# A change to a kernel

A Trainium2 kernel in raw Bass. Each change is traced through the code before it is run; then its result is given, and at the end why.

## The inputs

From the reference program:

~~~python
kernel_name = 'mk_cond_seq_d2_seqx_r2_1227d1'
~~~

The reference program's inputs, by name, type and shape:

~~~text
x: float32 [16, 512, 512]
condB_t: float32 [16]
itok_B_0_7: int32 [16]
L0_cond_W1: float32 [128, 512]
L0_cond_b1: float32 [512]
L0_cond_W2: float32 [512, 512]
L0_cond_b2: float32 [512]
L0_cond_Wsc: float32 [512, 512]
L0_cond_bsc: float32 [512]
L0_cond_Wsh: float32 [512, 512]
L0_cond_bsh: float32 [512]
L0_cond_gamma: float32 [512, 512]
L0_cond_beta: float32 [512, 512]
L0_cond_W_in: float32 [512, 512]
L0_cond_b_in: float32 [512]
L0_cond_W_out: float32 [512, 512]
L0_cond_b_out: float32 [512]
L1_cond_Wi: float32 [8, 512, 2048]
L1_cond_bi: float32 [8, 2048]
L1_cond_Wo: float32 [8, 2048, 512]
L1_cond_bo: float32 [8, 512]
L1_cond_gamma: float32 [8, 512]
L1_cond_beta: float32 [8, 512]
~~~

## The kernel

This version passes the check below. Parts that the changes do not touch are left out, as marked.

~~~python
from contextlib import ExitStack
import numpy as np
import concourse.bass as bass
from concourse import mybir
P = 128
F32 = mybir.dt.float32
F32R = mybir.dt.float32r
I32 = mybir.dt.int32
ACT = mybir.ActivationFunctionType
ALU = mybir.AluOpType
AXIS_X = mybir.AxisListType.X
B, S, D = 16, 512, 512
EMB = 128
EXPERTS, HID = 8, 2048
DC = D // P
ST = S // P
HT = HID // P
STEPS = B * HT
FIRST_PAIR = 2
LAG = 2
LAST = 5
EPS_A = 1e-5
EPS_B = 1e-12
B1, BIN, BOUT = (i * DC for i in range(3))
# ... lines 25 to 27 left out
ROUND = float(3 << 22)
PI_BELOW = 3.1415925
X_STATS, X_TOTALS, X_CENTRE, X_AFFINE, X_SILU, X_SPLIT, W_IN = range(7)
A_TOTALS, A_CENTRE, A_AFFINE, A_SILU, A_SPLIT, W_OUT, BO = range(7, 14)
STAGE_AT = {X_STATS: (-3,), X_TOTALS: (-1,), X_CENTRE: (-1,), X_AFFINE: (0,), X_SILU: (0,),
            X_SPLIT: (1,), W_IN: (2, 3, 4, 5),
            A_TOTALS: (7,), A_CENTRE: (8,), A_AFFINE: (9,), A_SILU: (9,), A_SPLIT: (10,),
            W_OUT: (11, 12, 13, 14), BO: (15,)}
STAGE_AT_1 = STAGE_AT | {X_STATS: (), X_TOTALS: (4,), X_CENTRE: (4,), X_AFFINE: (5,),
                         X_SILU: (5,), X_SPLIT: (6,), W_IN: (7, 7, 8, 8), A_TOTALS: (10,),
                         A_CENTRE: (10,), A_AFFINE: (11,), A_SILU: (11,), A_SPLIT: (12,),
                         W_OUT: (13, 13, 14, 14)}
STATS_FIRST = 1
BO_FIRST = 1
R_EVAC, R_STATS, R_CENTRE, R_OUT = 2, 6, 11, 12
TURN_AT = {2: (0, 1), 3: (1, 6), 4: (6, 11), 5: (11, 16)}
BLOCK = 32
QUADS = [(h, s) for h in range(P // BLOCK) for s in range(P // BLOCK)]
def turn_of(b, which):
    return 2 * b + which
def splits_before(turn):
    return (DC - 1) * min(turn, 2) + DC * max(turn - 2, 0)
def splits_of(b, which, c):
    return splits_before(turn_of(b, which)) + (c if b == 0 else c + 1)
def block_a_due(k, stage):
    for b in range(1, B):
        for m, at in enumerate((STAGE_AT_1 if b == 1 else STAGE_AT)[stage]):
            if k == HT * (b - 1) + at:
                yield b, m
def last_norm_due(k, at):
    b, rest = divmod(k - at, HT)
    if rest == 0 and 0 <= b - 1 < B - 1:
        yield b - 1
def const_columns():
    half = EMB // 2
    step = np.float32(-np.log(10000.0) / (half - 1))
    freq = np.exp((np.arange(half, dtype=np.float32) * step).astype(np.float64)).astype(np.float32)
    turns = np.repeat(np.float32([0.0, 0.25]), half)
    radians = np.repeat(np.float32([0.0, np.pi / 2]), half)
    return np.stack([np.concatenate([freq, freq]), turns, radians], axis=1).astype(np.float32)
def build(nc, xT, itok, head, W1, W2, cond_w, bias_rows, affine, W_in, W_out,
          expert_w, expert_bi, expert_rows, mv_dram, y):
    ctx = ExitStack()
    with ctx:
        def sb(name, shape, dt=F32):
            return ctx.enter_context(nc.sbuf_tensor(name, shape, dt))
        def ps(name):
            return ctx.enter_context(nc.psum_tensor(name, [P, 512], F32))
        def sem(name):
            return ctx.enter_context(nc.semaphore(name))
# ... lines 78 to 80 left out
        x_sb = [sb(f"x{n}", [P, DC, S]) for n in range(2)]
        work = sb("work", [P, DC, S])
# ... lines 83 to 86 left out
        NSTAGE = 3
        stage = sb("stage", [P, NSTAGE, 2, 2, 512])
        NWI, NWO = 2, 3
# ... lines 90 to 94 left out
        NG = 3
        g_hi = sb("g_hi", [P, NG, S], F32R)
        g_lo = sb("g_lo", [P, NG, S], F32R)
        EXTRA = STEPS - LAST + NG
        def of_k(ring, slots, extra, part):
            def at(k):
                if k < EXTRA:
                    return ring[:, k % slots, :]
                return extra[:, 2 * (k - EXTRA) + part, :]
            return at
        g_hi_of, g_lo_of = of_k(g_hi, NG, x2_hi[0], 0), of_k(g_lo, NG, x2_lo[0], 0)
        wo_hi_of, wo_lo_of = of_k(wo_hi, NWO, x2_hi[0], 1), of_k(wo_lo, NWO, x2_lo[0], 1)
        x2_turned = sb("x2_turned", [P, ST, D])
# ... lines 108 to 111 left out
        head_sb = sb("head_sb", [P, B + 3 + 3 * DC])
# ... lines 113 to 116 left out
        m1 = sb("m1", [P, DC, BLOCK])
        m2 = sb("m2", [P, DC, BLOCK])
        cond_sb = sb("cond_sb", [P, DC, 2, BLOCK])
        bn = sb("bn", [P, DC, 6])
        mv = sb("mv", [P, 2, 2])
        mv_all = sb("mv_all", [P, 2, P, 2])
        mean_bn = sb("mean_bn", [P, 2, 6])
        mean_all = sb("mean_all", [P, 4, 2])
# ... lines 125 to 133 left out
        rstd_r = sb("rstd_r", [P, ST])
        w1_raw = g_sb[:, 0, :]
        t_sb, cc, small_sb = head_sb[:, 0:B], head_sb[:, B:B + 3], head_sb[:, B + 3:]
        w2_raw = stage[:, 0].rearrange("p a b n -> p (a b) n")
        def cond_raw(m):
            return stage[:, 1 + m // 2, m % 2].rearrange("p h (c n) -> p (h c) n", n=2 * P)
        b2_row, bcond_row, bin_row = (x_sb[1][0:1, a:b, :].rearrange("p c n -> p (c n)")
                                      for a, b in ((0, 1), (1, 3), (3, 4)))
        ones = rows[0:1, 0, :]
        w_raw = [r_sb, x2_turned]
        out_acc = [ps(f"out_acc{n}") for n in range(ST)]
        hid_ps = [ps(f"hid_ps{n}") for n in range(2)]
        blk_ps = [ps(f"blk_ps{n}") for n in range(2)]
        ld_head, ld_idx, ld_w1, ld_bias = (sem(f"ld_{n}") for n in ("head", "idx", "w1", "bias"))
        ld_w2 = [sem("ld_w2a"), sem("ld_w2b")]
        ld_beta0 = sem("ld_beta0")
        ld_cond = [sem(f"ld_cond{m}") for m in range(DC)]
        ld_first = [sem("ld_first_a"), sem("ld_first_b")]
# ... lines 152 to 161 left out
        s_mm1, s_mm2, s_mmcond = (sem(f"s_mm{n}") for n in ("1", "2", "cond"))
        s_m1, s_m2, s_cond = sem("s_m1"), sem("s_m2"), sem("s_cond")
        s_m1turn = sem("s_m1turn")
        s_pad, s_ones = sem("s_pad"), sem("s_ones")
        s_zero, s_average = sem("s_zero"), sem("s_average")
        s_whi, s_wlo = sem("s_whi"), [sem("s_wlo0"), sem("s_wlo1")]
        s_wlopool = sem("s_wlopool")
        s_avg = sem("s_avg")
        s_dev, s_mean0, s_sq, s_var0 = sem("s_dev"), sem("s_mean0"), sem("s_sq"), sem("s_var0")
        s_half = sem("s_half")
        s_bn = sem("s_bn")
        s_mv = sem("s_mv")
        st_mv = sem("st_mv")
        ld_mv = sem("ld_mv")
# ... lines 176 to 186 left out
        s_bo = sem("s_bo")
# ... lines 188 to 193 left out
        s_turn = sem("s_turn")
        s_r, s_rbn, s_rmv, s_rcen, s_rout = (sem(f"s_r{n}") for n in ("", "bn", "mv", "cen", "out"))
        s_rve, s_rstd = sem("s_rve"), sem("s_rstd")
        ticks = range(STEPS + LAG)
        def mean_var(b, which):
            return mean_all[:, 2 * (b % 2) + which, :]
        def mean(b, which):
            return mean_var(b, which)[:, 0:1]
        def rstd(b, which):
            return rstd_all[:, 2 * (b % 2) + which:2 * (b % 2) + which + 1]
        def block_bank(b, which, m):
            if b:
                return blk_ps[m % 2]
            return cond_bank[m] if which else out_acc[m]
        cond_bank = hid_ps + blk_ps
        stat_bank = [hid_ps[1], blk_ps[1]]
        block = ctx.enter_context(nc.Block())
        @block.sync
        def _(sp):
            def load(dst, src, done):
                sp.dma_start(dst, src).then_inc(done, 16)
            def load_halves(dst, src, done):
                half = DC // 2
                for h in range(2):
                    load(dst[:, h * half:(h + 1) * half, :].rearrange("p c n -> p (c n)"),
                         src[:, h * half * D:(h + 1) * half * D], done[h])
            def load_cond(c):
                load(cond_raw(c).rearrange("p c n -> p (c n)"), cond_w[c], ld_cond[c])
            def load_affine(c):
                load(affine_sb[:, c].rearrange("p a n -> p (a n)"), affine[c], ld_affine[c])
            def load_w_in(c):
                load(w_raw[0][:, c, :], W_in[c * P:(c + 1) * P, :], ld_w_in[c])
            load(head_sb[:, :], head, ld_head)
            load(w1_raw, W1, ld_w1)
            load(x_sb[1][0:1, :, :].rearrange("p c n -> p (c n)"), bias_rows, ld_bias)
            load_halves(x_sb[0], xT[0], ld_first)
            load_halves(w2_raw, W2, ld_w2)
            load(affine_sb[:, 0, 0, :], affine[0, :, 0:S], ld_affine[0])
            load_cond(0)
            load(affine_sb[:, 0, 1, :], affine[0, :, S:2 * S], ld_beta0)
# ... lines 234 to 241 left out
            sp.wait_ge(ld_idx, 16)
            def load_x(b):
                if b >= 2:
                    sp.wait_ge(s_turn, len(QUADS) * (b - 1))
                else:
                    sp.wait_ge(s_blk, DC)
                load(x_sb[b % 2][:, :, :].rearrange("p c n -> p (c n)"), xT[b], ld_x[b % 2])
            def load_pair(p, expert):
                slot = p % NSTAGE
                if p < NSTAGE:
                    if p:
                        sp.wait_ge(s_mmcond, 2 * p)
                    else:
                        sp.wait_ge(s_mm2, 1)
                else:
                    sp.wait_ge(s_wolo, 2 * (p - NSTAGE) + 2)
                src = expert_w[bass.ds(expert, 1), p % (HT // 2)].rearrange("e p n -> p (e n)")
                sp.dma_start(stage[:, slot].rearrange("p a b n -> p (a b n)"), src) \
                  .then_inc(ld_stage[slot], 16)
            def load_bi(b, expert):
                if b >= 2:
                    sp.wait_ge(s_ghi, HT * (b - 1))
                    sp.wait_ge(s_bo, DC * (b - 1))
                sp.dma_start(bi_sb[:, b % 2, :], expert_bi[bass.ds(expert, 1)]
                             .rearrange("e p n -> p (e n)")).then_inc(ld_bi[b % 2], 16)
            def load_rows(b, expert):
                if b >= 1:
                    sp.wait_ge(s_rout, ST * b)
                sp.dma_start(rows[:, :, :].rearrange("p a n -> p (a n)"),
                             expert_rows[bass.ds(expert, 1), :].to_broadcast([P, 2 * D])) \
                  .then_inc(ld_rows, 16)
            def store_y(b):
                sp.wait_ge(s_rout, ST * (b + 1))
                sp.dma_start(y[b].rearrange("(s p) n -> p s n", p=P), r_sb[:, :, :]) \
                  .then_inc(st_y, 16)
# ... lines 277 to 279 left out
            for b in range(B):
                for j in range(per):
                    load_pair(per * b + j, expert)
                    if b == 0 and j == 1:
                        load_x(1)
                    if j == 0 and b >= 1:
                        if b >= 2:
                            store_y(b - 2)
                        load_rows(b - 1, row_expert)
                    if j == 4 and b + 2 < B:
                        load_x(b + 2)
                row_expert = expert
                if b + 1 < B:
# ... lines 293 to 301 left out
        def _(pe):
            def strips(bank, src, w, width, start=False, stop=False):
                for j in range(P // BLOCK):
                    last = pe.matmul(bank[BLOCK * j:BLOCK * (j + 1), 0:width], src, w(j),
                                     start=start, stop=stop)
                return last
            zeros = x2_hi[0][:, 0, :]
            def keep_warm(bank, n):
                for _ in range(n):
                    pe.matmul(bank[:, :], zeros[:, 0:P], zeros, start=True, stop=True)
            def average_of(which, col, src):
                cols = src.shape[1]
                pe.matmul(stat_bank[which][:, col:col + cols], average[:, :], src,
                          start=True, stop=True).then_inc(s_avg, 1)
            def of_w(w):
                split = w.rearrange("p (c j q) -> p j c q", j=P // BLOCK, q=BLOCK)
                return lambda j: split[:, j]
            def of_cond(w):
                return lambda j: w[:, j * 2 * BLOCK:(j + 1) * 2 * BLOCK]
            def scale_shift(c):
                bias = bcond_row[:, 2 * P * c:2 * P * (c + 1)]
                strips(cond_bank[c], ones[:, 0:BLOCK], of_cond(bias), 2 * BLOCK, start=True)
                pe.wait_ge(ld_cond[c], 16)
                for k in range(DC):
                    last = strips(cond_bank[c], m2[:, k, :], of_cond(cond_raw(c)[:, k, :]), 2 * BLOCK,
                                  stop=(k == DC - 1))
                last.then_inc(s_mmcond, 1)
            def b_in_products(m):
                pe.matmul(out_acc[m][:, :], bin_row[:, m * P:(m + 1) * P], ones, start=True, stop=False)
            pe.wait_ge(s_zero, 1)
            keep_warm(hid_ps[0], 7)
            pe.wait_ge(ld_w1, 16)
            pe.wait_ge(s_pad, 1)
            pe.wait_ge(s_sin, 1)
            strips(blk_ps[0], enc_sin[:, :], of_w(w1_raw), P, start=True, stop=True).then_inc(s_mm1, 1)
            keep_warm(hid_ps[0], 3)
            pe.wait_ge(s_ones, 1)
            pe.wait_ge(ld_bias, 16)
            b_in_products(1)
            pe.wait_ge(s_average, 1)
            pe.wait_ge(s_mv, 1)
            average_of(0, 0, mv[:, 0, 0:1])
            keep_warm(hid_ps[0], 1)
            pe.wait_ge(s_sq, 1)
            average_of(0, 1, dev[:, 0, 1:2])
            strips(blk_ps[1], ones[:, 0:BLOCK], of_w(b2_row), P, start=True)
            pe.wait_ge(s_pad, 2)
            pe.wait_ge(s_m1, DC)
            for k in range(DC):
                if k % 2 == 0:
                    pe.wait_ge(ld_w2[k // 2], 16)
                last = strips(blk_ps[1], m1[:, k, :], of_w(w2_raw[:, k, :]), P, stop=(k == DC - 1))
            last.then_inc(s_mm2, 1)
            b_in_products(0)
            pe.wait_ge(s_m2, 1)
            scale_shift(0)
            for m in range(2, DC):
                b_in_products(m)
            def three(dst, w, xs, start=False, stop=False):
                for i, (wp, xp) in enumerate(((0, 0), (0, 1), (1, 0))):
                    last = pe.matmul(dst, w[wp], xs[xp], start=start and i == 0, stop=stop and i == 2)
                return last
            def block_products(b, which, m, c):
                cols = slice(m * P, (m + 1) * P)
                return three(block_bank(b, which, m)[:, :],
                             (w_hi[which][:, c, cols], w_lo[which][:, c, cols]),
                             (h_hi[:, c, :], h_lo[:, c, :]), start=(c == 0), stop=(c == DC - 1))
            def first_products(which, m, c):
                cols = slice(m * P, (m + 1) * P)
                bank = block_bank(0, which, m)[:, :]
                start = which == 1 and c == 0
                if c == 0:
                    if m == 0:
                        pe.wait_ge(ld_w_out if which else ld_w_in[0], 16)
                        pe.wait_ge(s_silu, DC * which + 1)
                    return pe.matmul(bank, w_raw[which][:, 0, cols], work[:, 0, :], start=start, stop=False)
                stop = c == DC - 1
                if m == 0:
                    pe.wait_ge(s_hhi, splits_of(0, which, c))
                    if which and c < DC - 1:
                        pe.wait_ge(s_wlopool, c)
                    else:
                        pe.wait_ge(s_wlo[which], 1 if which else c)
                pe.matmul(bank, w_hi[which][:, c, cols], h_hi[:, c, :], start=False, stop=False)
                pe.matmul(bank, w_lo[which][:, c, cols], h_hi[:, c, :], start=False, stop=False)
                if m == 0:
                    pe.wait_ge(s_hlo, splits_of(0, which, c))
                last = pe.matmul(bank, w_hi[which][:, c, cols], h_lo[:, c, :], start=False, stop=stop)
                if stop:
                    last.then_inc(s_blk, 1)
                return last
            def block_tile(b, which, m):
# ... lines 394 to 402 left out
                for c in range(DC):
                    if m == 0:
                        pe.wait_ge(s_hlo, splits_of(b, which, c))
                    last = block_products(b, which, m, c)
                last.then_inc(s_blk, 1)
            def up(k):
                b, i = divmod(k, HT)
                pe.wait_ge(s_wilo, k + 1)
                if k >= 2:
                    pe.wait_ge(s_ghi, k - 1)
                for c in range(DC):
                    if i == 0:
                        pe.wait_ge(s_x2lo, DC * b + c + 1)
                    last = three(hid_ps[k % 2][:, :], (wi_hi[:, k % NWI, c, :], wi_lo[:, k % NWI, c, :]),
                                 (x2_hi[b % 2][:, c, :], x2_lo[b % 2][:, c, :]),
                                 start=(c == 0), stop=(c == DC - 1))
                last.then_inc(s_up, 1)
            def down(k, tiles=range(ST)):
                b, i = divmod(k, HT)
                pe.wait_ge(s_wolo, k + 1)
                pe.wait_ge(s_glo, k + 1)
                for s in tiles:
# ... lines 425 to 430 left out
                    if i == HT - 1 and s < ST - 1:
                        last.then_inc(s_acc, 1)
                return last
            for c in range(DC):
                for m in range(DC):
                    first_products(0, m, c)
                    if m == 0 and c + 1 < DC:
                        scale_shift(c + 1)
            keep_warm(blk_ps[0], 4)
            pe.wait_ge(s_mv, turn_of(0, 1) + 1)
# ... lines 441 to 460 left out
            for s in range(ST):
                for k in range(STEPS - LAST, STEPS):
                    last = down(k, [s])
            last.then_inc(s_down, LAST)
        @block.scalar
        def _(act):
            def copy(out, in_):
                return act.activation(out, in_, ACT.Copy)
            def load_table(function):
                act.activation(table_use[:, :], cc[:, 0:1], function)
            act.wait_ge(s_enc, 8)
            act.activation(enc_sin[:, 0:B], enc[:, 3, :], ACT.Sin).then_inc(s_sin, 1)
            load_table(ACT.Silu)
            act.wait_ge(ld_head, 16)
            act.wait_ge(s_m1turn, 1)
            for m in range(DC):
                act.activation(m1[:, m, 0:B], m1_raw[:, m, 0:B], ACT.Silu,
                               bias=small_sb[:, B1 + m:B1 + m + 1]).then_inc(s_m1, 1)
            def w_hi_part(n, c):
                act.wait_ge(ld_w_out if n else ld_w_in[c], 16)
                copy(w_hi[n][:, c, :], w_raw[n][:, c, :]).then_inc(s_whi, 1)
            def wi_hi_part(k):
                slot = k // 2 % NSTAGE
                act.wait_ge(ld_stage[slot], 16 * (k // 2 // NSTAGE + 1))
                if k >= NWI:
                    act.wait_ge(s_up, k - NWI + 1)
                copy(wi_hi[:, k % NWI].rearrange("p c n -> p (c n)"), stage[:, slot, k % 2, 0, :]) \
                    .then_inc(s_wihi, 1)
            def wo_hi_part(k):
                slot = k // 2 % NSTAGE
                if NWO <= k < EXTRA:
                    act.wait_ge(s_down, k - NWO + 1)
                copy(wo_hi_of(k), stage[:, slot, k % 2, 1, :]).then_inc(s_wohi, 1)
            def gelu(k):
                b, i = divmod(k, HT)
                if i == 0:
                    act.wait_ge(ld_bi[b % 2], 16 * (b // 2 + 1))
                act.wait_ge(s_up, k + 1)
                if k >= 2:
                    act.wait_ge(s_glo, k - 1)
                act.activation(g_sb[:, k % 2, :], hid_ps[k % 2][:, :], ACT.Gelu,
                               bias=bi_sb[:, b % 2, i:i + 1]).then_inc(s_gelu, 1)
                if NG <= k < EXTRA:
                    act.wait_ge(s_down, k - NG + 1)
                act.activation(g_hi_of(k), hid_ps[k % 2][:, :], ACT.Gelu,
                               bias=bi_sb[:, b % 2, i:i + 1]).then_inc(s_ghi, 1)
            def silu(b, which, c):
                at = work[:, c, :]
                if turn_of(b, which) == 0:
                    act.wait_ge(s_cond, c + 1)
                act.wait_ge(s_aff, DC * turn_of(b, which) + c + 1)
                act.activation(at, at, ACT.Silu, scale=cond_sb[:, c, 0, b:b + 1],
                               bias=cond_sb[:, c, 1, b:b + 1]).then_inc(s_silu, 1)
            def h_hi_part(b, which, c):
                if turn_of(b, which):
                    act.wait_ge(s_blk, DC * turn_of(b, which))
                act.wait_ge(s_silu, DC * turn_of(b, which) + c + 1)
                copy(h_hi[:, c, :], work[:, c, :]).then_inc(s_hhi, 1)
            def a_evac(b, m):
                act.wait_ge(s_blk, DC * turn_of(b, 0) + m + 1)
                act.activation(work[:, m, :], block_bank(b, 0, m)[:, :], ACT.Identity,
                               bias=small_sb[:, BIN + m:BIN + m + 1]).then_inc(s_a, 1)
            def x2_hi_part(b, m):
                if m == 0 and b >= 2:
                    act.wait_ge(s_up, HT * (b - 1))
                act.wait_ge(s_x2, DC * b + m + 1)
                copy(x2_hi[b % 2][:, m, :], x_sb[b % 2][:, m, :]).then_inc(s_x2hi, 1)
            def bo_part(b, m):
                act.wait_ge(s_x2lo, DC * b + m + 1)
                if m == 0:
                    act.wait_ge(ld_bi[b % 2], 16 * (b // 2 + 1))
                xm = x_sb[b % 2][:, m, :]
                act.activation(xm, xm, ACT.Identity, bias=bi_sb[:, b % 2, HT + m:HT + m + 1]) \
                   .then_inc(s_bo, 1)
# ... lines 535 to 580 left out
        def _(dve):
            def lo_part(out, full, hi):
                return dve.tensor_tensor(out, full, hi.bitcast(F32), ALU.subtract)
            def stats(b, which, m):
                turn = turn_of(b, which)
                if (b, which) == (0, 0):
                    dve.wait_ge(ld_first[m // 2], 16)
                elif b == 0:
                    dve.wait_ge(s_blk, m + 1)
                elif which:
                    dve.wait_ge(s_a, DC * (b - 1) + m + 1)
                else:
                    dve.wait_ge(ld_x[b % 2], 16 * ((b + 1) // 2))
                if turn >= 1:
                    dve.wait_ge(s_mv, turn)
                if (b, which) == (0, 1):
                    src = block_bank(0, 0, m)[:, :]
                else:
                    src = (work if which else x_sb[b % 2])[:, m, :]
                dve.bn_stats(bn[:, m, :], src).then_inc(s_bn, 1)
                if m == DC - 1:
                    dve.wait_ge(s_bn, DC * (turn + 1))
                    dve.bn_aggr(mv[:, which, :], bn[:, :, :]).then_inc(s_mv, 1)
            def totals(b, which):
                turn = turn_of(b, which) - 2
                both = mv_all[:, which, :, :]
                dve.wait_ge(ld_mv, 16 * (turn + 1))
                dve.bn_stats(mean_bn[:, which, :], both[:, :, 0]).then_inc(s_mean_bn, 1)
                dve.tensor_reduce(var_sum[:, which:which + 1], both[:, :, 1], AXIS_X, ALU.add) \
                   .then_inc(s_var_sum, 1)
                dve.wait_ge(s_mean_bn, turn + 1)
                dve.bn_aggr(mean_var(b, which), mean_bn[:, which, :]).then_inc(s_mean, 1)
            def first_mean(which):
                bank = stat_bank[which]
                dve.wait_ge(s_avg, 2 * which + 1)
                dve.tensor_tensor(dev[:, which, 0:1], mv[:, which, 0:1], bank[:, 0:1], ALU.subtract) \
                   .then_inc(s_dev, 1)
                dve.tensor_copy(mean(0, which), bank[:, 0:1]).then_inc(s_mean0, 1)
                dve.wait_ge(s_dev, which + 1)
                dve.scalar_tensor_tensor(out=dev[:, which, 1:2], in0=dev[:, which, 0:1],
                                         scalar=dev[:, which, 0:1], in1=mv[:, which, 1:2],
                                         op0=ALU.mult, op1=ALU.add).then_inc(s_sq, 1)
            def first_var(which):
                dve.wait_ge(s_avg, 2 * which + 2)
                dve.tensor_scalar(mean_var(0, which)[:, 1:2], stat_bank[which][:, 1:2], EPS_A, None,
                                  ALU.add).then_inc(s_var0, 1)
            def centre(b, which, c):
                if b == 0:
                    dve.wait_ge(s_mean0, which + 1)
                else:
                    dve.wait_ge(s_mean, turn_of(b, which) - 1)
# ... lines 632 to 637 left out
                else:
                    src = (work if which else x_sb[b % 2])[:, c, :]
                dve.scalar_tensor_tensor(out=work[:, c, :], in0=src,
                                         scalar=mean(b, which),
                                         in1=affine_sb[:, c, 0, :], op0=ALU.subtract, op1=ALU.mult) \
                   .then_inc(s_cen, 1)
            def affine(b, which, c):
                at = work[:, c, :]
                if (b, which, c) == (0, 0, 0):
                    dve.wait_ge(ld_beta0, 16)
                dve.wait_ge(s_stat, turn_of(b, which) + 1)
                dve.wait_ge(s_cen, DC * turn_of(b, which) + c + 1)
                dve.scalar_tensor_tensor(out=at, in0=at, scalar=rstd(b, which),
                                         in1=affine_sb[:, c, 1, :], op0=ALU.mult, op1=ALU.add) \
                   .then_inc(s_aff, 1)
            def h_lo_part(b, which, c):
                dve.wait_ge(s_hhi, splits_of(b, which, c))
                lo_part(h_lo[:, c, :], work[:, c, :], h_hi[:, c, :]).then_inc(s_hlo, 1)
            def x2_evac(b, m):
                dve.wait_ge(s_blk, DC * turn_of(b, 1) + m + 1)
                xm = x_sb[b % 2][:, m, :]
                bank = block_bank(b, 1, m)
                dve.scalar_tensor_tensor(out=xm, in0=bank[:, :],
                                         scalar=small_sb[:, BOUT + m:BOUT + m + 1], in1=xm,
                                         op0=ALU.add, op1=ALU.add).then_inc(s_x2, 1)
            def x2_lo_part(b, m):
                dve.wait_ge(s_x2hi, DC * b + m + 1)
                lo_part(x2_lo[b % 2][:, m, :], x_sb[b % 2][:, m, :], x2_hi[b % 2][:, m, :]) \
                    .then_inc(s_x2lo, 1)
            def turn(b, q):
                h, s = QUADS[q]
                if q == 0:
                    dve.wait_ge(s_bo, DC * (b + 1))
                    if b >= 1:
                        dve.wait_ge(s_r, ST * b)
                quad = lambda t, n: t[BLOCK * n:BLOCK * (n + 1)]
                src = quad(x_sb[b % 2], h).rearrange("p c (t q j) -> p c t q j", q=P // BLOCK, j=BLOCK)
                dst = quad(x2_turned, s).rearrange("p t (c q j) -> p c t q j", q=P // BLOCK, j=BLOCK)
                dve.transpose(dst[:, :, :, h, :], src[:, :, :, s, :]).then_inc(s_turn, 1)
            def gelu_lo_part(k):
                dve.wait_ge(s_ghi, k + 1)
                lo_part(g_lo_of(k), g_sb[:, k % 2, :], g_hi_of(k)).then_inc(s_glo, 1)
            def wi_lo_part(k):
                dve.wait_ge(s_wihi, k + 1)
                lo_part(wi_lo[:, k % NWI].rearrange("p c n -> p (c n)"),
                        stage[:, k // 2 % NSTAGE, k % 2, 0, :],
                        wi_hi[:, k % NWI].rearrange("p c n -> p (c n)")).then_inc(s_wilo, 1)
            def wo_lo_part(k):
                dve.wait_ge(s_wohi, k + 1)
                lo_part(wo_lo_of(k), stage[:, k // 2 % NSTAGE, k % 2, 1, :], wo_hi_of(k)) \
                    .then_inc(s_wolo, 1)
            def r_evac(b, s):
                if b >= 1:
                    dve.wait_ge(st_y, 16 * b)
                dve.wait_ge(s_turn, len(QUADS) * (b + 1))
                if s < ST - 1:
                    dve.wait_ge(s_acc, (ST - 1) * b + s + 1)
                else:
                    dve.wait_ge(s_down, HT * (b + 1))
                dve.tensor_tensor(r_sb[:, s, :], out_acc[s][:, :], x2_turned[:, s, :], ALU.add) \
                   .then_inc(s_r, 1)
            def r_stats(b, s):
                dve.wait_ge(s_r, ST * b + s + 1)
                dve.bn_stats(bn_r[:, s, :], r_sb[:, s, :]).then_inc(s_rbn, 1)
            def r_mean_var(b, s):
                dve.wait_ge(s_rbn, ST * b + s + 1)
                dve.bn_aggr(mv_r[:, s, :], bn_r[:, s, :]).then_inc(s_rmv, 1)
            def r_guard(b, s):
                dve.wait_ge(s_rmv, ST * b + s + 1)
                dve.tensor_scalar(ve_r[:, s:s + 1], mv_r[:, s, 1:2], EPS_B, None, ALU.add).then_inc(s_rve, 1)
            def r_centre(b, s):
                dve.wait_ge(ld_rows, 16 * (b + 1))
                dve.wait_ge(s_rmv, ST * b + s + 1)
                dve.scalar_tensor_tensor(out=r_sb[:, s, :], in0=r_sb[:, s, :],
                                         scalar=mv_r[:, s, 0:1], in1=rows[:, 0, :],
                                         op0=ALU.subtract, op1=ALU.mult).then_inc(s_rcen, 1)
            def r_out(b, s):
                dve.wait_ge(s_rstd, ST * b + s + 1 if b == B - 1 else ST * (b + 1))
                dve.wait_ge(s_rcen, ST * b + s + 1)
                dve.scalar_tensor_tensor(out=r_sb[:, s, :], in0=r_sb[:, s, :],
                                         scalar=rstd_r[:, s:s + 1], in1=rows[:, 1, :],
                                         op0=ALU.mult, op1=ALU.add).then_inc(s_rout, 1)
# ... lines 720 to 737 left out
            def w_lo_part(n, c, his):
                dve.wait_ge(s_whi, his)
                lo_part(w_lo[n][:, c, :], w_raw[n][:, c, :], w_hi[n][:, c, :]).then_inc(s_wlo[n], 1)
            def cond_turn(c):
                dve.wait_ge(s_mmcond, c + 1)
                dve.transpose(cond_sb[:, c].rearrange("p k r -> p (k r)"), cond_bank[c][:, 0:2 * BLOCK]) \
                   .then_inc(s_cond, 1)
# ... lines 745 to 750 left out
            dve.wait_ge(s_mm2, 1)
            dve.transpose(m2[:, :, :].rearrange("p c r -> p (c r)"), blk_ps[1][:, 0:P]).then_inc(s_m2, 1)
            centre(0, 0, 0)
            cond_turn(0)
# ... lines 755 to 792 left out
            x2_lo_part(0, DC - 1)
            wo_lo_part(0)
            wo_lo_part(1)
            w_lo_part(1, 0, 8)
            w_lo_part(0, 0, 8)
            for k in ticks:
                for b in last_norm_due(k, R_EVAC):
                    for s in range(ST):
# ... lines 801 to 815 left out
                if k == STATS_FIRST:
                    for m in range(DC):
                        stats(1, 0, m)
                for which, (totals_at, centre_at, affine_at, split_at) in enumerate(
                        ((X_TOTALS, X_CENTRE, X_AFFINE, X_SPLIT), (A_TOTALS, A_CENTRE, A_AFFINE, A_SPLIT))):
                    for b, _ in block_a_due(k, totals_at):
                        totals(b, which)
# ... lines 823 to 826 left out
                                stage_of(b, which, c)
                for b, m in block_a_due(k, W_IN):
                    stats(b, 1, m)
                if 0 <= k < STEPS and k % HT in TURN_AT:
                    for q in range(*TURN_AT[k % HT]):
                        turn(k // HT, q)
                for stage_at, stages in ((R_STATS, (r_stats, r_mean_var)),
                                         (R_CENTRE, (r_centre,)), (R_OUT, (r_out,))):
# ... lines 835 to 846 left out
        def _(pool):
            def spread(b, which):
                turn = turn_of(b, which) - 2
                pool.wait_ge(s_mv, turn_of(b, which) + 1)
                pool.dma_start(mv_dram[turn].rearrange("(p a) -> p a", a=2), mv[:, which, :]) \
                    .then_inc(st_mv, 16)
                pool.wait_ge(st_mv, 16 * (turn + 1))
                pool.dma_start(mv_all[:, which, :, :].rearrange("p a n -> p (a n)"),
                               mv_dram[turn:turn + 1, :].to_broadcast([P, 2 * P])) \
                    .then_inc(ld_mv, 16)
            def power(b, which, ve):
                pool.tensor_tensor(rstd(b, which), ve, minus_half[:, 0:1], ALU.pow).then_inc(s_stat, 1)
            def first_rstd(which):
                pool.wait_ge(s_var0, which + 1)
                power(0, which, mean_var(0, which)[:, 1:2])
            def norm_rstd(b, which):
                turn = turn_of(b, which) - 2
                pool.wait_ge(s_var_sum, turn + 1)
                pool.tensor_scalar(var_part[:, 0:1], var_sum[:, which:which + 1], 1.0 / P, EPS_A,
                                   ALU.mult, ALU.add).then_inc(s_ve, 1)
                pool.wait_ge(s_mean, turn + 1)
                pool.wait_ge(s_ve, turn + 1)
                pool.tensor_tensor(var_part[:, 1:2], var_part[:, 0:1], mean_var(b, which)[:, 1:2],
                                   ALU.add).then_inc(s_ve2, 1)
                pool.wait_ge(s_ve2, turn + 1)
                power(b, which, var_part[:, 1:2])
            def norm_stats(b, which):
                spread(b, which)
                norm_rstd(b, which)
            def row_rstd(b, s, n):
                pool.wait_ge(s_rve, ST * b + s + n)
                pool.tensor_tensor(rstd_r[:, s:s + n], ve_r[:, s:s + n], minus_half[:, 0:n], ALU.pow) \
                    .then_inc(s_rstd, n)
            def row_stats(b):
                pool.wait_ge(s_rmv, ST * (b + 1))
                pool.tensor_scalar(ve_r[:, :], mv_r[:, :, 1], 1.0, EPS_B, ALU.mult, ALU.add) \
                    .then_inc(s_rve, ST)
                row_rstd(b, 0, ST)
            pool.memset(x2_hi[0][:, 0, :].bitcast(F32), 0.0).then_inc(s_zero, 1)
            pool.memset(enc_sin[:, B:], 0.0).then_inc(s_pad, 1)
            pool.memset(m1[:, :, B:], 0.0).then_inc(s_pad, 1)
            pool.memset(ones, 1.0).then_inc(s_ones, 1)
            pool.wait_ge(s_half, 1)
            first_rstd(0)
            for c in range(1, DC - 1):
                pool.wait_ge(s_whi, DC - 1 + c)
                pool.tensor_tensor(w_lo[1][:, c, :], w_raw[1][:, c, :], w_hi[1][:, c, :].bitcast(F32),
                                   ALU.subtract).then_inc(s_wlopool, 1)
            first_rstd(1)
            norm_stats(1, 0)
            for k in ticks:
                for b, _ in block_a_due(k, X_STATS):
                    norm_stats(b, 0)
                for b, m in block_a_due(k, W_IN):
                    if m == DC - 1:
                        norm_stats(b, 1)
                for b in last_norm_due(k, R_STATS):
                    row_stats(b)
            for s in range(ST):
                row_rstd(B - 1, s, 1)
def pack_experts(Wi, Wo):
    wi = Wi.reshape(EXPERTS, DC, P, HT, P).transpose(0, 3, 2, 1, 4).reshape(EXPERTS, HT, P, D)
    wo = Wo.reshape(EXPERTS, HT, P, D)
    both = np.concatenate([wi, wo], axis=3).reshape(EXPERTS, HT // 2, 2, P, 2 * D)
    return np.ascontiguousarray(both.transpose(0, 1, 3, 2, 4).reshape(EXPERTS, HT // 2, P, 4 * D))
def kernel(**inputs):
# ... lines 913 to 915 left out
    A = {name[8:]: value for name, value in a.items() if name.startswith("L0_cond_")}
    E = {name[8:]: value for name, value in a.items() if name.startswith("L1_cond_")}
    def columns(v):
        return v.reshape(-1, P).T
    def chunks(w):
        return w.reshape(DC, P, D).transpose(1, 0, 2).reshape(P, DC * D)
    arrays = {
# ... lines 923 to 927 left out
        "cond_w": np.stack([A["Wsc"], A["Wsh"]]).reshape(2, DC, P, DC, P // BLOCK, BLOCK)
                    .transpose(3, 2, 1, 4, 0, 5).reshape(DC, P, 2 * DC * P),
        "bias_rows": np.concatenate([A["b2"], np.stack([A["bsc"], A["bsh"]])
                                     .reshape(2, DC, P // BLOCK, BLOCK).transpose(1, 2, 0, 3).reshape(-1),
                                     A["b_in"]]).reshape(1, -1),
        "affine": np.stack([A["gamma"].T, A["beta"].T]).reshape(2, DC, P, S).transpose(1, 2, 0, 3)
                    .reshape(DC, P, 2 * S),
        "W_in": A["W_in"], "W_out": chunks(A["W_out"]),
# ... lines 936 to 942 left out
    args = {name[3:]: nc.dram_tensor(name, value.shape, mybir.dt.from_np(value.dtype),
                                     kind="ExternalInput").ap() for name, value in arrays.items()}
    args["y"] = nc.dram_tensor("out_y", (B, S, D), F32, kind="ExternalOutput").ap()
    args["mv_dram"] = nc.dram_tensor("mv_dram", (2 * B, 2 * P), F32, kind="Internal").ap()
# ... lines 947 to 950 left out
~~~

## The check

Each version is built for the chip and then run in the instruction-level simulator with its race detector on. The run must end, and the outputs must be finite and agree with the reference within bounds. A version can fail by a data race, a semaphore race, a deadlock, NaN or inf, wrong values, a read of memory that it has not written, or a refusal by the build. The simulator fills memory that was never written with NaN and refuses most reads of bytes that still belong to an earlier tile. The race detector takes semaphore waits and drains, with what follows from them, as order. Queue order serves between TensorE's matmuls and transposes, except in the row-tile case below; on another engine it does not order a compute instruction's write after an earlier compute instruction's read, whatever the distance. It also counts as data races, when nothing orders them, two engines on one PSUM bank and 32-partition quadrant, reads included; two matmuls from different row tiles of one tiling mode into one bank and quadrant; and two Pool instructions in which different Q7 cores both read or both write the same 16 partitions, the cores being counted from each operand's start partition. A wait on an engine's compute instruction covers its earlier compute instructions. Most reads of SBUF or PSUM bytes last written under another tensor's name are refused, padding included.

## Change 1, to the kernel above

~~~diff
--- before.py
+++ after.py
@@ -33,7 +33,7 @@
             X_SPLIT: (1,), W_IN: (2, 3, 4, 5),
             A_TOTALS: (7,), A_CENTRE: (8,), A_AFFINE: (9,), A_SILU: (9,), A_SPLIT: (10,),
             W_OUT: (11, 12, 13, 14), BO: (15,)}
-STAGE_AT_1 = STAGE_AT | {X_STATS: (), X_TOTALS: (4,), X_CENTRE: (4,), X_AFFINE: (5,),
+STAGE_AT_1 = STAGE_AT | {X_STATS: (), X_TOTALS: (3,), X_CENTRE: (3,), X_AFFINE: (4,),
                          X_SILU: (5,), X_SPLIT: (6,), W_IN: (7, 7, 8, 8), A_TOTALS: (10,),
                          A_CENTRE: (10,), A_AFFINE: (11,), A_SILU: (11,), A_SPLIT: (12,),
                          W_OUT: (13, 13, 14, 14)}
@@ -41,6 +41,7 @@
 BO_FIRST = 1
 R_EVAC, R_STATS, R_CENTRE, R_OUT = 2, 6, 11, 12
 TURN_AT = {2: (0, 1), 3: (1, 6), 4: (6, 11), 5: (11, 16)}
+TURN_AT_0 = {2: (0, 3), 5: (3, 5), 7: (5, 9), 8: (9, 13), 9: (13, 16)}
 BLOCK = 32
 QUADS = [(h, s) for h in range(P // BLOCK) for s in range(P // BLOCK)]
 def turn_of(b, which):
@@ -118,6 +119,7 @@
         m2 = sb("m2", [P, DC, BLOCK])
         cond_sb = sb("cond_sb", [P, DC, 2, BLOCK])
         bn = sb("bn", [P, DC, 6])
+        mean_less = sb("mean_less", [P, DC])
         mv = sb("mv", [P, 2, 2])
         mv_all = sb("mv_all", [P, 2, P, 2])
         mean_bn = sb("mean_bn", [P, 2, 6])
@@ -134,11 +136,11 @@
         rstd_r = sb("rstd_r", [P, ST])
         w1_raw = g_sb[:, 0, :]
         t_sb, cc, small_sb = head_sb[:, 0:B], head_sb[:, B:B + 3], head_sb[:, B + 3:]
+        b_in = small_sb[:, BIN:BIN + DC]
         w2_raw = stage[:, 0].rearrange("p a b n -> p (a b) n")
         def cond_raw(m):
             return stage[:, 1 + m // 2, m % 2].rearrange("p h (c n) -> p (h c) n", n=2 * P)
-        b2_row, bcond_row, bin_row = (x_sb[1][0:1, a:b, :].rearrange("p c n -> p (c n)")
-                                      for a, b in ((0, 1), (1, 3), (3, 4)))
+        b2_row, bcond_row = (x_sb[1][0:1, a:b, :].rearrange("p c n -> p (c n)") for a, b in ((0, 1), (1, 3)))
         ones = rows[0:1, 0, :]
         w_raw = [r_sb, x2_turned]
         out_acc = [ps(f"out_acc{n}") for n in range(ST)]
@@ -169,7 +171,7 @@
         s_avg = sem("s_avg")
         s_dev, s_mean0, s_sq, s_var0 = sem("s_dev"), sem("s_mean0"), sem("s_sq"), sem("s_var0")
         s_half = sem("s_half")
-        s_bn = sem("s_bn")
+        s_bn, s_bnbias = sem("s_bn"), sem("s_bnbias")
         s_mv = sem("s_mv")
         st_mv = sem("st_mv")
         ld_mv = sem("ld_mv")
@@ -207,27 +209,24 @@
             return cond_bank[m] if which else out_acc[m]
         cond_bank = hid_ps + blk_ps
         stat_bank = [hid_ps[1], blk_ps[1]]
+        HALF = DC // 2 * S
+        def half(t, h):
+            return t[:, h * (DC // 2):(h + 1) * (DC // 2), :].rearrange("p c n -> p (c n)")
         block = ctx.enter_context(nc.Block())
         @block.sync
         def _(sp):
             def load(dst, src, done):
                 sp.dma_start(dst, src).then_inc(done, 16)
-            def load_halves(dst, src, done):
-                half = DC // 2
-                for h in range(2):
-                    load(dst[:, h * half:(h + 1) * half, :].rearrange("p c n -> p (c n)"),
-                         src[:, h * half * D:(h + 1) * half * D], done[h])
             def load_cond(c):
                 load(cond_raw(c).rearrange("p c n -> p (c n)"), cond_w[c], ld_cond[c])
             def load_affine(c):
                 load(affine_sb[:, c].rearrange("p a n -> p (a n)"), affine[c], ld_affine[c])
             def load_w_in(c):
                 load(w_raw[0][:, c, :], W_in[c * P:(c + 1) * P, :], ld_w_in[c])
-            load(head_sb[:, :], head, ld_head)
             load(w1_raw, W1, ld_w1)
-            load(x_sb[1][0:1, :, :].rearrange("p c n -> p (c n)"), bias_rows, ld_bias)
-            load_halves(x_sb[0], xT[0], ld_first)
-            load_halves(w2_raw, W2, ld_w2)
+            for h in range(2):
+                load(half(x_sb[0], h), xT[0, :, h * HALF:(h + 1) * HALF], ld_first[h])
+            load(half(w2_raw, 1), W2[:, HALF:2 * HALF], ld_w2[1])
             load(affine_sb[:, 0, 0, :], affine[0, :, 0:S], ld_affine[0])
             load_cond(0)
             load(affine_sb[:, 0, 1, :], affine[0, :, S:2 * S], ld_beta0)
@@ -280,13 +279,13 @@
             for b in range(B):
                 for j in range(per):
                     load_pair(per * b + j, expert)
-                    if b == 0 and j == 1:
-                        load_x(1)
+                    if b == 0 and j in (1, 7):
+                        load_x(1 + j // 7)
                     if j == 0 and b >= 1:
                         if b >= 2:
                             store_y(b - 2)
                         load_rows(b - 1, row_expert)
-                    if j == 4 and b + 2 < B:
+                    if j == 4 and 1 <= b and b + 2 < B:
                         load_x(b + 2)
                 row_expert = expert
                 if b + 1 < B:
@@ -326,37 +325,35 @@
                     last = strips(cond_bank[c], m2[:, k, :], of_cond(cond_raw(c)[:, k, :]), 2 * BLOCK,
                                   stop=(k == DC - 1))
                 last.then_inc(s_mmcond, 1)
-            def b_in_products(m):
-                pe.matmul(out_acc[m][:, :], bin_row[:, m * P:(m + 1) * P], ones, start=True, stop=False)
             pe.wait_ge(s_zero, 1)
             keep_warm(hid_ps[0], 7)
             pe.wait_ge(ld_w1, 16)
             pe.wait_ge(s_pad, 1)
             pe.wait_ge(s_sin, 1)
             strips(blk_ps[0], enc_sin[:, :], of_w(w1_raw), P, start=True, stop=True).then_inc(s_mm1, 1)
-            keep_warm(hid_ps[0], 3)
             pe.wait_ge(s_ones, 1)
             pe.wait_ge(ld_bias, 16)
-            b_in_products(1)
+            strips(blk_ps[1], ones[:, 0:BLOCK], of_w(b2_row), P, start=True)
+            keep_warm(hid_ps[0], 10)
+            def w2_half(h):
+                pe.wait_ge(ld_w2[h], 16)
+                for k in range(h * (DC // 2), (h + 1) * (DC // 2)):
+                    last = strips(blk_ps[1], m1[:, k, :], of_w(w2_raw[:, k, :]), P, stop=(k == DC - 1))
+                return last
+            pe.wait_ge(s_pad, 2)
+            pe.wait_ge(s_m1, DC)
+            w2_half(0)
+            keep_warm(hid_ps[0], 3)
             pe.wait_ge(s_average, 1)
             pe.wait_ge(s_mv, 1)
             average_of(0, 0, mv[:, 0, 0:1])
-            keep_warm(hid_ps[0], 1)
+            w2_half(1).then_inc(s_mm2, 1)
             pe.wait_ge(s_sq, 1)
             average_of(0, 1, dev[:, 0, 1:2])
-            strips(blk_ps[1], ones[:, 0:BLOCK], of_w(b2_row), P, start=True)
-            pe.wait_ge(s_pad, 2)
-            pe.wait_ge(s_m1, DC)
-            for k in range(DC):
-                if k % 2 == 0:
-                    pe.wait_ge(ld_w2[k // 2], 16)
-                last = strips(blk_ps[1], m1[:, k, :], of_w(w2_raw[:, k, :]), P, stop=(k == DC - 1))
-            last.then_inc(s_mm2, 1)
-            b_in_products(0)
+            keep_warm(hid_ps[0], 4)
             pe.wait_ge(s_m2, 1)
             scale_shift(0)
-            for m in range(2, DC):
-                b_in_products(m)
+            keep_warm(blk_ps[1], 7)
             def three(dst, w, xs, start=False, stop=False):
                 for i, (wp, xp) in enumerate(((0, 0), (0, 1), (1, 0))):
                     last = pe.matmul(dst, w[wp], xs[xp], start=start and i == 0, stop=stop and i == 2)
@@ -369,12 +366,11 @@
             def first_products(which, m, c):
                 cols = slice(m * P, (m + 1) * P)
                 bank = block_bank(0, which, m)[:, :]
-                start = which == 1 and c == 0
                 if c == 0:
                     if m == 0:
                         pe.wait_ge(ld_w_out if which else ld_w_in[0], 16)
                         pe.wait_ge(s_silu, DC * which + 1)
-                    return pe.matmul(bank, w_raw[which][:, 0, cols], work[:, 0, :], start=start, stop=False)
+                    return pe.matmul(bank, w_raw[which][:, 0, cols], work[:, 0, :], start=True, stop=False)
                 stop = c == DC - 1
                 if m == 0:
                     pe.wait_ge(s_hhi, splits_of(0, which, c))
@@ -434,7 +430,7 @@
             for c in range(DC):
                 for m in range(DC):
                     first_products(0, m, c)
-                    if m == 0 and c + 1 < DC:
+                    if m == (0 if c else 1) and c + 1 < DC:
                         scale_shift(c + 1)
             keep_warm(blk_ps[0], 4)
             pe.wait_ge(s_mv, turn_of(0, 1) + 1)
@@ -468,6 +464,9 @@
                 return act.activation(out, in_, ACT.Copy)
             def load_table(function):
                 act.activation(table_use[:, :], cc[:, 0:1], function)
+            act.dma_start(head_sb[:, :], head).then_inc(ld_head, 16)
+            act.dma_start(half(w2_raw, 0), W2[:, 0:HALF]).then_inc(ld_w2[0], 16)
+            act.dma_start(x_sb[1][0:1, 0:3, :].rearrange("p c n -> p (c n)"), bias_rows).then_inc(ld_bias, 16)
             act.wait_ge(s_enc, 8)
             act.activation(enc_sin[:, 0:B], enc[:, 3, :], ACT.Sin).then_inc(s_sin, 1)
             load_table(ACT.Silu)
@@ -600,6 +599,11 @@
                 dve.bn_stats(bn[:, m, :], src).then_inc(s_bn, 1)
                 if m == DC - 1:
                     dve.wait_ge(s_bn, DC * (turn + 1))
+                    if (b, which) == (0, 1):
+                        means = bn[:, :, 1:6:3]
+                        dve.tensor_tensor(means, means, b_in.unsqueeze(2).to_broadcast([P, DC, 2]), ALU.add) \
+                           .then_inc(s_bnbias, 1)
+                        dve.wait_ge(s_bnbias, 1)
                     dve.bn_aggr(mv[:, which, :], bn[:, :, :]).then_inc(s_mv, 1)
             def totals(b, which):
                 turn = turn_of(b, which) - 2
@@ -615,7 +619,11 @@
                 dve.wait_ge(s_avg, 2 * which + 1)
                 dve.tensor_tensor(dev[:, which, 0:1], mv[:, which, 0:1], bank[:, 0:1], ALU.subtract) \
                    .then_inc(s_dev, 1)
-                dve.tensor_copy(mean(0, which), bank[:, 0:1]).then_inc(s_mean0, 1)
+                if which:
+                    dve.tensor_tensor(mean_less[:, :], bank[:, 0:1].to_broadcast([P, DC]), b_in, ALU.subtract) \
+                       .then_inc(s_mean0, 1)
+                else:
+                    dve.tensor_copy(mean(0, which), bank[:, 0:1]).then_inc(s_mean0, 1)
                 dve.wait_ge(s_dev, which + 1)
                 dve.scalar_tensor_tensor(out=dev[:, which, 1:2], in0=dev[:, which, 0:1],
                                          scalar=dev[:, which, 0:1], in1=mv[:, which, 1:2],
@@ -638,7 +646,7 @@
                 else:
                     src = (work if which else x_sb[b % 2])[:, c, :]
                 dve.scalar_tensor_tensor(out=work[:, c, :], in0=src,
-                                         scalar=mean(b, which),
+                                         scalar=mean_less[:, c:c + 1] if (b, which) == (0, 1) else mean(b, which),
                                          in1=affine_sb[:, c, 0, :], op0=ALU.subtract, op1=ALU.mult) \
                    .then_inc(s_cen, 1)
             def affine(b, which, c):
@@ -670,6 +678,8 @@
                     dve.wait_ge(s_bo, DC * (b + 1))
                     if b >= 1:
                         dve.wait_ge(s_r, ST * b)
+                    else:
+                        dve.wait_ge(s_wlo[1], 2)
                 quad = lambda t, n: t[BLOCK * n:BLOCK * (n + 1)]
                 src = quad(x_sb[b % 2], h).rearrange("p c (t q j) -> p c t q j", q=P // BLOCK, j=BLOCK)
                 dst = quad(x2_turned, s).rearrange("p t (c q j) -> p c t q j", q=P // BLOCK, j=BLOCK)
@@ -793,8 +803,6 @@
             x2_lo_part(0, DC - 1)
             wo_lo_part(0)
             wo_lo_part(1)
-            w_lo_part(1, 0, 8)
-            w_lo_part(0, 0, 8)
             for k in ticks:
                 for b in last_norm_due(k, R_EVAC):
                     for s in range(ST):
@@ -816,6 +824,8 @@
                 if k == STATS_FIRST:
                     for m in range(DC):
                         stats(1, 0, m)
+                    w_lo_part(1, 0, 8)
+                    w_lo_part(0, 0, 8)
                 for which, (totals_at, centre_at, affine_at, split_at) in enumerate(
                         ((X_TOTALS, X_CENTRE, X_AFFINE, X_SPLIT), (A_TOTALS, A_CENTRE, A_AFFINE, A_SPLIT))):
                     for b, _ in block_a_due(k, totals_at):
@@ -827,8 +837,8 @@
                                 stage_of(b, which, c)
                 for b, m in block_a_due(k, W_IN):
                     stats(b, 1, m)
-                if 0 <= k < STEPS and k % HT in TURN_AT:
-                    for q in range(*TURN_AT[k % HT]):
+                if 0 <= k < STEPS:
+                    for q in range(*(TURN_AT if k >= HT else TURN_AT_0).get(k % HT, (0, 0))):
                         turn(k // HT, q)
                 for stage_at, stages in ((R_STATS, (r_stats, r_mean_var)),
                                          (R_CENTRE, (r_centre,)), (R_OUT, (r_out,))):
@@ -928,8 +938,8 @@
         "cond_w": np.stack([A["Wsc"], A["Wsh"]]).reshape(2, DC, P, DC, P // BLOCK, BLOCK)
                     .transpose(3, 2, 1, 4, 0, 5).reshape(DC, P, 2 * DC * P),
         "bias_rows": np.concatenate([A["b2"], np.stack([A["bsc"], A["bsh"]])
-                                     .reshape(2, DC, P // BLOCK, BLOCK).transpose(1, 2, 0, 3).reshape(-1),
-                                     A["b_in"]]).reshape(1, -1),
+                                     .reshape(2, DC, P // BLOCK, BLOCK).transpose(1, 2, 0, 3).reshape(-1)])
+                       .reshape(1, -1),
         "affine": np.stack([A["gamma"].T, A["beta"].T]).reshape(2, DC, P, S).transpose(1, 2, 0, 3)
                     .reshape(DC, P, 2 * S),
         "W_in": A["W_in"], "W_out": chunks(A["W_out"]),
~~~

### Trace

1. The diff, in order.
- `STAGE_AT_1`: block 1's totals and centre move to tick 3, its affine to 4.
- `TURN_AT_0`: a spread schedule for `turn(0, q)` into `x2_turned`.
- New tensor `mean_less` [128, 4]; new view `b_in`; `bin_row` removed; new semaphore `s_bnbias`.
- SP: `load_halves` replaced by `half`. The head, the first half of W2 and the bias rows are issued from ACT.
- SP: `load_x(2)` moves from j=4 to j=7.
- PE: `b_in_products` removed, W2 products split in two, warm-ups moved, `start=True` for both first products, `scale_shift(1)` one product later.
- DVE: b_in added to `bn` means, `mean_less` made and used in `centre`.
- DVE: `turn` waits on `s_wlo[1]`; two `w_lo_part` calls move to tick 1.
- Host: `bias_rows` loses b_in.

2. Load shapes. HALF = 2*512 = 1024. `half(w2_raw, 0)` covers chunks 0 and 1 against `W2[:, 0:1024]`, and half 1 covers 1024:2048. The split of `x_sb[0]` matches likewise. `bias_rows` is now 512 + 1024 = 1536 elements, and `x_sb[1][0:1, 0:3, :]` holds 1536. `b2_row` takes chunk 0 and `bcond_row` chunks 1 and 2, as packed. DMAs from ACT are legal, since the Trainium skill's DMA page names SP and ACT as HWDGE issuers. Each load keeps its own semaphore and a wait of 16.

3. Does ACT touch the head before it lands? Its first activation follows `act.wait_ge(s_enc, 8)`. The encoding producer is left out, but `act.wait_ge(ld_head, 16)` still stands before m1. ACT's DMAs wait on nothing, so they cannot block.

4. PE start. `strips(blk_ps[1], ones..., start=True)` now precedes ten warm-ups on `hid_ps[0]`. The group stays open through `w2_half(0)`, three warm-ups on `hid_ps[0]`, and `average_of(0, 0)` on `hid_ps[1]`. The warm-ups and `average_of(0, 0)` do not touch `blk_ps[1]`, and bits clear only in the bank written, so the partial sum survives. `w2_half(1)` stops at k=3 and increments `s_mm2` to 1.

5. Does the new PE order deadlock with DVE? PE now needs `s_m1` = 4 before `average_of(0, 0)`, while DVE's `first_mean(0)` waits `s_avg` 1. If DVE ran `first_mean(0)` before the transpose that raises `s_m1turn`, the two would lock. That DVE stretch is left out (lines 745 to 750) and the diff does not change it. No printed line shows the bad order. After that, `w2_half(1)` needs only `ld_w2[1]`, so DVE's wait for `s_mm2` is met whether or not `first_var(0)` comes first: `average_of(0, 1)` waits only `s_sq`. This place stays a residual risk.

6. Warm-ups against readers. `keep_warm(hid_ps[0], 4)` precedes `scale_shift(0)`, whose start overwrites the bank. `keep_warm(blk_ps[1], 7)` follows `pe.wait_ge(s_m2, 1)`, which is DVE's only read of that bank by then. `scale_shift(1)` overwrites `hid_ps[1]`, where DVE reads statistics. It follows `first_products(0, 0, 0)`, which waits `s_silu` 1. That rests on `s_aff`, then `s_stat`, then `s_var0`, so both reads are over.

7. Stage slot 0: `load_pair(0)` waits `s_mm2` 1, after both halves were awaited and read. `x_sb[1]`: `load_x(1)` waits `s_blk` 4. The last bias-row reader is `scale_shift(3)`, at c=2, m=0, before any `s_blk` increment on PE.

8. First products. With c=0, `start=True` clears each of four `out_acc` banks once, and c=1..3 accumulate. For c=0 the condition is m==1, for c=1 and 2 it is m==0, so `scale_shift` 1, 2, 3 each run once. Does `silu(0, 0, 1)` wait for `s_cond` 2 in a circle? `scale_shift(1)` needs `s_silu` 1, `ld_w_in[0]` and `ld_cond`, and not `s_silu` 2, so no circle.

9. b_in arithmetic. `bn[:, :, 1:6:3]` picks fields 1 and 4, shape [128, 4, 2]. `b_in` is `small_sb[:, 4:8]`, broadcast to the same shape. If those fields are the two partial means, shifting them leaves the deviations right, and `bn_aggr` then sees the true spread between chunks. The Trainium skill does not say the field layout; a step of 3 in six fields agrees with two triples. The addition follows `dve.wait_ge(s_bn, 8)`, and `dve.wait_ge(s_bnbias, 1)` precedes the aggregate. The next `bn` write, `stats(1, 0, 0)`, waits `s_mv` 2.

10. Centre: old data were a + b_in less mean; new are a less (mean − b_in), the same value. `mean_less` has one PSUM input and one SBUF input, which the PSUM page allows. All four columns are written before `s_mean0` reaches 2, and `centre` waits for 2. Is `mean(0, 1)` still read elsewhere, now unwritten? Only `centre` reads it, and the new conditional avoids it. `first_var(1)` writes column 1 of that pair, the one `first_rstd` uses. The source lines inside `centre` are left out; stats for (0, 1) do read `block_bank(0, 0, m)`, consistent with this.

11. Is `b_in` loaded for DVE? ACT waits `ld_head`, raises `s_m1`, PE raises `s_mm2`, and DVE waits on it. Closed even without the hidden lines.

12. Deferred `w_lo_part`. `x2_turned` is `w_raw[1]`. `w_lo_part(1, 0, 8)` now reads it after the stats at tick 1, and `turn(0, 0)` at tick 2 writes it. Queue order on DVE does not order a write after a read. The added `dve.wait_ge(s_wlo[1], 2)` does, if the count is right: PE waits `s_wlo[1]` 1 for c=3, Pool makes c=1, 2 under `s_wlopool`, so c=0 gives 2. `w_lo_part(0, 0, 8)` reads `r_sb`, first rewritten by `r_evac` at tick 18, after many waits. Could PE read `w_lo` chunk 0 too early? Block 1's products begin at tick 7 and wait `s_hlo` at `splits_of(1, 0, 0)` = 6 + 1 = 7; that `h_lo_part` is at tick 6, and a wait covers earlier DVE work.

13. Turns: 3+2+4+4+3 = 16 over ticks 2, 5, 7, 8, 9, each q once. q=0 waits `s_bo` 4 at tick 2. Later blocks use the old table. `r_evac` for block 0 waits `s_turn` 16 at tick 18.

14. SP at block 0: j=1 gives `load_x(1)`, j=7 gives `load_x(1 + 1)`. `load_x(2)` waits `s_turn` 16, reached at tick 9. `load_pair(7)` before it waits `s_wolo` 10. What lies behind it is `load_bi(1)` and pair 8, needed near tick 16. `stats(2, 0, ·)` at tick 13 waits `ld_x[0]` 16. No circle. At b=1, j=4 gives `load_x(3)`; the last is b=13, `load_x(15)`.

15. Block 1's earlier centre. At tick 3 totals wait `ld_mv` 16; Pool's `spread(1, 0)` needs `s_mv` 3 from tick 1. `centre` overwrites `work`; its block 0 readers (ACT split, `h_lo`, PE on chunk 0) end before `s_blk` 8, awaited by `x2_evac`. Affine at tick 4 waits `s_stat` 3, which Pool raises from the tick 3 totals, and `s_cen`. ACT's silu at 5 waits `s_aff`.

16. Weighing: the riskiest new access is the turn's write of `x2_turned` over the deferred read, closed by `dve.wait_ge(s_wlo[1], 2)`. What remains is the unseen DVE order around `s_m1turn`, where a deadlock would arise, and the `bn` field layout. No printed line leads to a failure, so the forecast is a pass.

Verdict before the run: it passes the check (chance of passing: 85 in 100).

### Result

The version passed the check. It also gave the right result on a Trainium2 chip.

## Why change 1 passed

A near version failed with a data race:

~~~text
RaceCondition: Single-core race (core 0)
WRITE(x2_turned) without proper synchronization with prior op READ(x2_turned) which is DVE instruction #81, but this WRITE is only synchronized with DVE instructions through #79.
Prior Instruction I-14354 : DVE TensorTensor wait:S[s_whi]>=8 out=[dt.float32r@w1_lo_set:[[2048, 128], [1, 512]]] in=[dt.float32@x2_turned_set:[[2048, 128], [1, 512]], dt.float32@w1_hi_set:[[2048, 128], [1, 512]]] op=AluOpType.subtract  update:S[s_wlo1]++1
Current Instruction I-14364 : DVE StreamTranspose wait:S[s_bo]>=4 out=[dt.float32@x2_turned_set:[[2048, 32], [128, 4], [512, 4], [1, 32]]] in=[dt.float32@x0_set:[[2048, 32], [128, 16], [1, 32]]]  update:S[s_turn]++1
~~~

From that version to this one:

~~~diff
--- before.py
+++ after.py
@@ -42,5 +42,5 @@
 R_EVAC, R_STATS, R_CENTRE, R_OUT = 2, 6, 11, 12
 TURN_AT = {2: (0, 1), 3: (1, 6), 4: (6, 11), 5: (11, 16)}
-TURN_AT_0 = {2: (0, 2), 5: (2, 4), 7: (4, 6), 8: (6, 8), 9: (8, 12), 13: (12, 13), 14: (13, 14), 15: (14, 16)}
+TURN_AT_0 = {2: (0, 3), 5: (3, 5), 7: (5, 9), 8: (9, 13), 9: (13, 16)}
 BLOCK = 32
 QUADS = [(h, s) for h in range(P // BLOCK) for s in range(P // BLOCK)]
@@ -280,6 +280,6 @@
                 for j in range(per):
                     load_pair(per * b + j, expert)
-                    if b <= 1 and j == 1:
-                        load_x(b + 1)
+                    if b == 0 and j in (1, 7):
+                        load_x(1 + j // 7)
                     if j == 0 and b >= 1:
                         if b >= 2:
@@ -679,4 +679,6 @@
                     if b >= 1:
                         dve.wait_ge(s_r, ST * b)
+                    else:
+                        dve.wait_ge(s_wlo[1], 2)
                 quad = lambda t, n: t[BLOCK * n:BLOCK * (n + 1)]
                 src = quad(x_sb[b % 2], h).rearrange("p c (t q j) -> p c t q j", q=P // BLOCK, j=BLOCK)
~~~

The place most likely to break is `x2_turned`. It is also `w_raw[1]`. The change moves `w_lo_part(1, 0, 8)`, which reads chunk 0 on the Vector engine, to tick 1, and `turn(0, 0)` overwrites that tensor on the same engine at tick 2. By the check's stated rule, queue order there does not order a write after an earlier read.

The line that holds is `dve.wait_ge(s_wlo[1], 2)`. Chunks 1 and 2 go through `s_wlopool`, so `s_wlo[1]` reaches 2 only with the late subtraction.

The near version lacks that `else` branch. Its message names this pair: the TensorTensor I-14354 reads `x2_turned` and updates `s_wlo1`, and the StreamTranspose I-14364 writes it with only `wait:S[s_bo]>=4`. The write is ordered through instruction #79, while the read is #81.

Before the change the subtraction stood ahead of `stats(1, 0, m)`. Its `dve.wait_ge(s_bn, DC * (turn + 1))` waits on later Vector instructions, and so likely covered the read. The move put the read behind that wait.

The trace in hindsight. The forecast was right, and step 12 decided it: it found the moved read, the tick 2 overwrite, and the wait with its count of 2. Step 5 rested on the unseen Vector order around `s_m1turn`, and the pass shows that no deadlock arises there. Step 9 inferred the `bn` field layout from the stride of 3, and the right values in the simulator and on the chip settle it. Step 10 leaned on left-out source lines inside `centre`, which the pass also supports. Step 3 left the producer of `s_enc` open, and the run ended without a hang.

To carry over. When a Vector read of a reused buffer is moved later, look for a wait between it and the next Vector write of that buffer that counts the read itself or a later Vector instruction. A wait that used to follow the read may now precede it.
